# A change to a kernel

A Trainium2 kernel in raw Bass. Each change is traced through the code before it is run; then its result is given, and at the end why.

## The inputs

From the reference program:

~~~python
kernel_name = 'mk_flamingo_gated_d4_seqx_r8_1a2d3a'
~~~

The reference program's inputs, by name, type and shape:

~~~text
x: float32 [128, 64, 128]
ctx_768: float32 [128, 64, 96]
mask_BxS2_bk0: bool [128, 64]
mask_BxS2_bf1: bool [128, 64]
g_xattn: float32 [4]
g_ffn: float32 [4]
L0_xattn_W_q: float32 [128, 512]
L0_xattn_W_k: float32 [96, 512]
L0_xattn_W_v: float32 [96, 512]
L0_xattn_W_o: float32 [512, 128]
L0_xattn_b_o: float32 [128]
L0_ffn_sim_matrix: float32 [128, 16]
L0_ffn_gates: float32 [16]
L0_ffn_q_proj: float32 [16, 128, 64]
L0_ffn_k_proj: float32 [16, 128, 64]
L0_ffn_v_proj: float32 [16, 128, 64]
L0_ffn_o_proj: float32 [16, 64, 128]
L1_xattn_Wq: float32 [128, 512]
L1_xattn_Wk: float32 [96, 512]
L1_xattn_Wv: float32 [96, 512]
L1_xattn_Wo: float32 [512, 128]
L1_xattn_bo: float32 [128]
L1_ffn_w_freq_real: float32 [128, 128]
L1_ffn_w_freq_imag: float32 [128, 128]
L1_ffn_bias: float32 [128]
L2_xattn_Wq: float32 [128, 128]
L2_xattn_bq: float32 [128]
L2_xattn_Wk: float32 [96, 128]
L2_xattn_bk: float32 [128]
L2_xattn_Wv: float32 [96, 128]
L2_xattn_bv: float32 [128]
L2_xattn_Wo: float32 [128, 128]
L2_xattn_bo: float32 [128]
L2_ffn_gate_w: float32 [32, 128]
L2_ffn_gate_bias: float32 [32]
L2_ffn_expert_gate: float32 [32, 64, 128]
L2_ffn_expert_up: float32 [32, 64, 128]
L2_ffn_expert_down: float32 [32, 128, 64]
L2_ffn_shared_gate: float32 [128, 128]
L2_ffn_shared_up: float32 [128, 128]
L2_ffn_shared_down: float32 [128, 128]
L3_xattn_g_norm: float32 [128]
L3_xattn_null_kv: float32 [2, 64]
L3_xattn_Wq: float32 [128, 1024]
L3_xattn_Wkv: float32 [96, 2048]
L3_xattn_Wout: float32 [1024, 128]
L3_xattn_g_out: float32 [128]
L3_ffn_U1: float32 [128, 32]
L3_ffn_V1: float32 [32, 512]
L3_ffn_b1: float32 [512]
L3_ffn_U2: float32 [512, 32]
L3_ffn_V2: float32 [32, 128]
L3_ffn_b2: float32 [128]
~~~

## The kernel

This version passes the check below. Parts that the changes do not touch are left out, as marked.

~~~python
import concourse.bass as bass
from concourse import mybir
from contextlib import ExitStack
import numpy as np
FP = mybir.dt.float32
FR = mybir.dt.float32r
U8 = mybir.dt.uint8
ALU = mybir.AluOpType
ACT = mybir.ActivationFunctionType
AX = mybir.AxisListType
P = 128
S = 64
D = 128
DC = 96
TG = 4
GT = TG * P
HP = 8
DH = 64
# ... lines 19 to 29 left out
class Chip:
    def __init__(self, nc, ctx):
        self.nc, self.ctx, self.own, self.w = nc, ctx, [], {}
    def sbuf(self, name, shape, dt=FP):
        return self.ctx.enter_context(self.nc.sbuf_tensor(name, shape, dt))
# ... lines 35 to 46 left out
    def carve(self, area=None):
        at = [0]
        area = self.work if area is None else area
        def take(shape):
            n = int(np.prod(shape))
# ... lines 52 to 59 left out
        return take
def setup(c, d):
    nc = c.nc
    V, A, T, G = nc.vector, nc.scalar, nc.tensor, nc.gpsimd
    def res(name, shape, dt=FP):
        t = c.sbuf(name, shape, dt)
        c.w[name] = t
        return t
    ntile = c.ntile
    res("x", [P, ntile, D])
    res("ident", [P, P])
    res("tg", [P, 8])
    early = c.early = res("early", [P, 8 * 4 * D + NE0 * QKV + NE0 * DH // P * D])
    at = [0]
    def place(name, shape, parts=P):
        n = int(np.prod(shape))
        t = early[0:parts, at[0]:at[0] + n]
        c.w[name] = t if len(shape) == 1 else t.rearrange("p (a b) -> p a b", b=shape[-1])
        at[0] += n
    for n in ("l0", "l1"):
        place(n + "_wq", [4 * D]), place(n + "_wk", [4 * D], DC), place(n + "_wv", [4 * D], DC), place(n + "_wo", [4, D])
    place("l0f_w", [NE0 * QKV]), place("l0f_o", [NE0 * DH // P, D])
    at[0] = 0
    place("l2f_g", [W2N]), place("l2f_u", [W2N]), place("l2f_d", [W2N // P, D])
    res("l3_wq", [P, 8 * D])
    res("l3_wk", [DC, 8 * D])
    res("l3_wv", [DC + 1, 8 * D])
    res("l3_wo", [P, 8, D])
    res("l2_wq", [P, D]), res("l2_wk", [DC, D]), res("l2_wve", [DC, 2, DH]), res("l2_wo", [P, D])
    for n in ("l2_wq", "l2_wk", "l2_wo"):
        c.w[n] = c.w[n][:, :]
    c.w["l2_wve"] = c.w["l2_wve"][:, :, :]
    for n in ("l3_wq", "l3_wk", "l3_wv"):
        c.w[n] = c.w[n][:, :]
    c.w["l3_wo"] = c.w["l3_wo"][:, :, :]
    res("l2_bcol", [P, 3])
    res("rows", [P, 6, D])
    res("hm4", [P, 4])
    res("nkcol", [P, 1])
    res("nvcol", [P, 1])
# ... lines 100 to 106 stand in the diff
    res("l0f_sim", [P, NE0])
    res("dup", [P, P])
    res("l0f_sig", [P, NE0])
    res("causal", [P, P])
    res("iota16", [P, NE0])
    res("l2f_wr", [P, NE2])
    res("l2f_bias", [P, NE2])
    res("tri4", [P, 4, 4])
    res("ones", [P, P])
    res("simsq", [P, NE0]), res("simn2", [P, NE0])
    c.boot = Boot(c, d)
class Boot:
    def __init__(self, c, d):
        self.c, self.d = c, d
        self.xv = d["x"].rearrange("(n p) c -> p n c", p=P)
        sem = lambda n: c.sem("boot_" + n)
        self.wk, self.wq, self.wv, self.wo, self.x0, self.x1, self.x2, self.xr, self.ctx, self.ctx1 = (
            sem(n) for n in ("wk", "wq", "wv", "wo", "x0", "x1", "x2", "xr", "ctx", "ctx1"))
        self.ident, self.tg, self.gates, self.rows, self.null, self.rest = (sem(n) for n in ("ident", "tg", "gates", "rows", "null", "rest"))
        self.consts, self.squares, self.simn, self.clipped, self.power, self.tanh, self.exp, self.sig, self.rows_ready = (
            sem(n) for n in ("consts", "squares", "simn", "clipped", "power", "tanh", "exp", "sig", "rows_ready"))
        w = c.w
        self.nulls = [(w["l3_wo"], d["l3_wo"]), (w["nvcol"][:, :], d["nvcol"]), (w["gncol"][:, :], d["gncol"]),
                      (w["l3_wq"], d["l3_wq"]), (w["nkcol"][:, :], d["nkcol"])]
        self.others = [(w[n], d[n]) for n in ("l0f_w", "l0f_o")]
        self.others += [(w["dup"][:, :], d["dup"]), (w["causal"][:, :], d["causal"]), (w["iota16"][:, :], d["iota16"])]
        self.others += [(w[n], d[n]) for n in ("l1_wq", "l1_wk", "l1_wv", "l1_wo")]
        self.others += [(w[n], d[n]) for n in ("l2_wq", "l2_wk", "l2_wve", "l2_wo", "l3_wk", "l3_wv")]
        self.others += [(w["hm4"][:, :], d["hm4"]), (w["l2_bcol"][:, :], d["l2_bcol"]), (w["l3f_b1"][:, :], d["l3f_b1"]),
                        (w["l3f_u1"][:, :], d["l3f_u1"]), (w["l3f_v1"][:, :], d["l3f_v1"]),
                        (w["l3f_u2"][:, :, :], d["l3f_u2"]), (w["l3f_v2"][:, :], d["l3f_v2"]),
                        (w["l2f_wr"][:, :], d["l2f_wr"]), (w["l2f_bias"][:, :], d["l2f_bias"]), (w["tri4"][:, :, :], d["tri4"])]
    def rows_of(self, lo, hi):
        return self.c.w["x"][:, lo:hi, :], self.xv[:, lo:hi, :]
    def sync_first(self, sp):
        c, d = self.c, self.d
        sp.dma_start(*self.rows_of(0, TG)).then_inc(self.x0, 16)
        sp.dma_start(c.ctx01[0:DC, 0, :], d["ctxT"][:, 0:GT]).then_inc(self.ctx, 16)
        sp.dma_start(c.w["ident"][:, :], d["ident"]).then_inc(self.ident, 16)
        sp.dma_start(*self.rows_of(TG, 2 * TG)).then_inc(self.x1, 16)
        sp.dma_start(c.ctx01[0:DC, 1, :], d["ctxT"][:, GT:2 * GT]).then_inc(self.ctx1, 16)
    def sync_second(self, sp):
        c, d, n = self.c, self.d, self.c.ntile
        sp.dma_start(c.w["rows"][:, :, :], d["rows"]).then_inc(self.rows, 16)
# ... lines 151 to 163 left out
        c, d, A = self.c, self.d, self.c.nc.scalar
# ... lines 165 to 167 left out
        c, A = self.c, self.c.nc.scalar
# ... lines 169 to 184 left out
        c, T = self.c, self.c.nc.tensor
# ... lines 186 to 192 left out
    def vector_rows(self, ve):
        c, V = self.c, self.c.nc.vector
        ve.wait_ge(self.rows, 16)
        ve.wait_ge(self.tanh, 1)
        for row, gate in ((0, 0), (1, 1), (2, 5), (3, 2), (4, 7), (5, 3)):
            last = V.tensor_scalar(c.w["rows"][:, row, :], c.w["rows"][:, row, :], c.w["tg"][:, gate:gate + 1], None, ALU.mult)
# ... lines 199 to 213 left out
class Norm:
# ... lines 215 to 261 left out
    def bias(self, pool, g):
        c, G = self.c, self.c.nc.gpsimd
        pool.wait_ge(self.ready, g + 1)
        G.tensor_tensor(self.xg(g), self.xg(g), bc(c.w["rows"][:, self.bias_row, :], 1, TG), ALU.add).then_inc(self.biased, 1)
    def pool(self, pool, g):
        for r in range(self.n):
            self.rstd(pool, g, r)
        if self.bias_row is not None:
            self.bias(pool, g)
# ... lines 271 to 301 left out
def split_low(c, low, x, high):
    return c.nc.vector.tensor_tensor(low, x, high.bitcast(FP), ALU.subtract)
def product3(c, out, lhs, rhs):
    (lh, ll), (rh, rl) = lhs, rhs
    T = c.nc.tensor
    T.matmul(out, lh, rh, start=True, stop=False)
    T.matmul(out, lh, rl, start=False, stop=False)
    return T.matmul(out, ll, rh, start=False, stop=True)
# ... lines 310 to 317 left out
def need(eng, sem, v):
    if not isinstance(v, int) or v > 0:
        eng.wait_ge(sem, v)
# ... lines 321 to 334 left out
def wide_attention(c, d, layer, boot=None):
    nc = c.nc
    V, A, T, G = nc.vector, nc.scalar, nc.tensor, nc.gpsimd
# ... lines 338 to 349 left out
    hn, hT = c.hn, w([GT])
    cs = w([GT])
    keys_area = c.carve(c.early) if null else w
    kT, qT = [w([NJ, 2 * TG * SW]) for _ in range(2)], [keys_area([NJ, GT]) for _ in range(2)]
# ... lines 354 to 360 left out
    ch, cl = [r([GT]) for _ in range(2)], [r([GT]) for _ in range(2)]
    vh, vl = [r([TG, 3, S]) for _ in range(2)], [r([TG, 3, S]) for _ in range(2)]
    nhq = 1 if null else 2
    hh, hl = [r([GT]) for _ in range(nhq)], [r([GT]) for _ in range(nhq)]
# ... lines 365 to 368 left out
    if null:
        y = w([TG, D])
        fst, fmv, frstd = w([TG, 6]), w([TG, 2]), w([TG])
    jobs = [c.ps[:, 0, :], c.ps[:, 1, :]]
    ps_s = c.ps[:, 2:4, :].rearrange("p s (j k) -> p (s j) k", k=P)[:, :, 0:SW]
    ps_t = c.ps[:, 4, :].rearrange("p (j q) -> p j q", q=P)
    value_bank = lambda t: c.ps[:, 0 if t == 1 else 4, :]
    ps_o = c.ps[:, 5:7, 0:NJ * S].rearrange("p b (j q) -> p b j q", q=S)
    acc = c.ps[:, 7, :].rearrange("p (t c) -> p t c", c=D)
# ... lines 378 to 381 left out
    ht_full, ht_out, hq_high, hq_low, high, low = (sem(n) for n in ("ht_full", "ht_out", "hq_high", "hq_low", "high", "low"))
    v_full, v_done, k_full, k_done, q_full, q_done = (sem(n) for n in ("v_full", "v_done", "k_full", "k_done", "q_full", "q_done"))
    s_ready, s_read, max_ready, sub_ready, exp_ready = (sem(n) for n in ("s", "s_read", "max", "sub", "exp"))
    sum_ready, rec_ready, p_ready, pt_ready, pt_out = (sem(n) for n in ("sum", "rec", "p", "pt", "pt_out"))
# ... lines 386 to 409 left out
    with nc.Block() as block:
        @block.sync
        def _(sp):
            def load(dst, s, un):
                sp.dma_start(dst[0:DC, :], d["ctxT"][:, bass.ds(un.g * GT, GT)]).then_inc(s, 16)
# ... lines 415 to 421 left out
            def body(it, last):
                for u in range(2):
                    un = Unit(it, u, passes)
                    if not (u == 1 and isinstance(it, int) and it == units // 2 - 2):
                        sp.wait_ge(low, un.k + 3)
# ... lines 427 to 438 left out
        def _(pool):
            def split(un, raw=cs):
                if raw is cs:
                    pool.wait_ge(cs_in, (un.k - 1) * 16)
                G.tensor_tensor(ch[un.u][0:DC, :], raw[0:DC, :], c.zero[0:DC, 0:GT], ALU.add).then_inc(high, 1)
                pool.wait_ge(high, un.k + 1)
                G.tensor_tensor(cl[un.u][0:DC, :], raw[0:DC, :], ch[un.u][0:DC, :].bitcast(FP), ALU.subtract).then_inc(low, 1)
            def split_rows(g, i):
                pool.wait_ge(hq_high, g + 1)
                G.tensor_tensor(hl[i], hT, hh[i].bitcast(FP), ALU.subtract).then_inc(hq_low, 1)
            def spread(un, part):
                pool.wait_ge((high, low)[part], un.k + 1)
# ... lines 451 to 455 left out
            def scale_probs(n, un, t):
                pool.wait_ge(rec_ready, n + 1)
                G.tensor_tensor(pn[t % 2], pr[t % 2][:, :, 0:S], bc(rec[t % 2], 2, S), ALU.mult).then_inc(p_ready, 1)
# ... lines 459 to 463 left out
            def add(g):
                pool.wait_ge(fin_y, g + 1)
                G.tensor_tensor(y, y, bc(c.w["rows"][:, 5, :], 1, TG), ALU.mult).then_inc(fin_yg, 1)
# ... lines 467 to 484 left out
            def body(it, last):
                for u in range(2):
                    for t in range(TG):
# ... lines 488 to 519 left out
                        if t == 2 and not null and not prior and u == 0:
                            if boot:
                                pool.wait_ge(boot.rows_ready, 1)
                            norm.bias(pool, 0), norm.bias(pool, 1)
                        if t == 2 and not null and not last:
                            norm.bias(pool, un.k + 2)
# ... lines 526 to 533 left out
        def _(te):
# ... lines 535 to 555 left out
            def scores(n, un, t):
                need(te, sub_ready, n)
                te.sem_inc(scores_begun, 1)
                for j in range(NJ):
                    for b in range(2):
                        for e in range(2):
                            rows, cols = slice(e * DH, e * DH + DH), slice(t * P + b * S, t * P + b * S + S)
                            keys = slice((2 * t + b) * SW, (2 * t + b + 1) * SW)
                            last = T.matmul(ps_s[b * S:b * S + S, (e ^ b) * NJ + j, :], qT[un.u][rows, j, cols], kT[un.u][rows, j, keys],
                                            start=True, stop=True)
                last.then_inc(s_ready, 1)
            def attend(t):
                te.sem_inc(attend_begun, 1)
                for j in range(NJ):
                    for b in range(2):
                        for s in range(2):
                            e = s ^ b
                            rows = slice(s * S, s * S + S)
                            last = T.matmul(ps_o[e * DH:e * DH + DH, b, j, :], vp[t % 2][rows, e, j, :], ptT[rows, j, b * S:b * S + S],
                                            start=True, stop=True)
                last.then_inc(o_ready, 1)
            def project(n, un, t):
                te.wait_ge(ot_out, n + 1)
                if t == 0 and un.p == 0:
                    need(te, acc_out if null else added, un.g)
# ... lines 581 to 586 left out
            te.wait_ge(low, 1)
# ... lines 588 to 606 left out
            te.wait_ge(low, 2)
# ... lines 608 to 624 left out
            def step(it, u, t, last):
                un, n = Unit(it, u, passes), it * 8 + (4 * u + t)
                end = last and u == 1
                te.wait_ge(p_ready, n + 1)
                need(te, pt_out, n)
# ... lines 630 to 646 left out
                if t < 2 or not end:
# ... lines 648 to 650 left out
                    if boot and isinstance(it, int) and it == 0 and u == 0 and t == 3:
                        te.wait_ge(sub_ready, n + 2)
                        boot.tensor(te, c.ps[:, 3, S:S + NE0])
# ... lines 654 to 660 left out
                if has_target(u, t, last):
# ... lines 662 to 666 left out
                    if t == 2:
                        te.wait_ge(low, target.k + 1)
# ... lines 669 to 679 left out
        def _(act):
            def take_key(un, j, bank):
                act.wait_ge(k_full, un.k * 4 + j + 1)
                A.activation(kT[un.u][:, j, :].rearrange("p (c k) -> p c k", k=SW)[:, :, 0:S], jobs[bank].rearrange("p (c k) -> p c k", k=S),
                             ACT.Copy).then_inc(k_done, 1)
            def take_query(un, j, bank):
                act.wait_ge(q_full, un.k * 4 + j + 1)
                A.activation(qT[un.u][:, j, :], jobs[bank], ACT.Copy).then_inc(q_done, 1)
            def take_values(n, t, src):
                act.wait_ge(v_full, n + 1)
                A.activation(vp[t % 2].rearrange("p e j c -> p (e j c)"), src, ACT.Copy).then_inc(v_done, 1)
            def take_hT(g):
                act.wait_ge(ht_full, g + 1)
                need(act, hq_low, g)
                A.activation(hT, c.ps[:, 4, :], ACT.Copy).then_inc(ht_out, 1)
            def rows_high(g, i):
                act.wait_ge(ht_out, g + 1)
                A.activation(hh[i], hT, ACT.Copy).then_inc(hq_high, 1)
# ... lines 698 to 700 left out
            def mask_rows(un):
                tiles = mask[:, bass.ds(un.g * TG, TG), :]
                A.activation(nm[un.u][:, :, 0:S], tiles, ACT.Copy, bias=NEG, scale=-NEG).then_inc(nm_ready, 1)
            def weights_high(dst, src, parts):
                for p in range(passes):
                    cols = slice(p * HP * DH, (p + 1) * HP * DH)
                    A.activation(dst[0:parts, cols], src[:, cols], ACT.Copy).then_inc(w_high, 1)
# ... lines 708 to 713 left out
            A.activation(ch[0][0:DC, :], c.ctx01[0:DC, 0, :], ACT.Copy).then_inc(high, 1)
# ... lines 715 to 720 left out
            if null:
                for i in range(2):
                    last_row = slice(DC, DC + 1)
                    ones = bc(c.w["ones"][last_row, :], 1, TG * 3 * S // P)
                    A.activation(vh[i][last_row, :, :, :].rearrange("c t b k -> c (t b k)").rearrange("c (n k) -> c n k", k=P), ones, ACT.Copy,
                                 scale=-1.0)
                    A.activation(vl[i][last_row, :, :, :].rearrange("c t b k -> c (t b k)").rearrange("c (n k) -> c n k", k=P), ones, ACT.Copy,
                                 scale=0.0)
                    A.activation(kT[i].rearrange("p j (c k) -> p j c k", k=SW)[:, :, :, S],
                                 bc(c.w["nkcol"][:, 0:1].broadcast_to((P, 2 * TG)), 1, NJ), ACT.Copy)
                    A.activation(nm[i][:, :, S], c.zero[:, 0:TG], ACT.Copy).then_inc(edges, 1)
# ... lines 732 to 736 left out
            A.activation(ch[1][0:DC, :], c.ctx01[0:DC, 0 if null else 1, :], ACT.Copy).then_inc(high, 1)
# ... lines 738 to 751 left out
            def body(it, last):
                for u in range(2):
                    for t in range(TG):
# ... lines 755 to 757 left out
                        A.activation(ptT.rearrange("p j q -> p (j q)"), c.ps[:, 4, :], ACT.Copy).then_inc(pt_out, 1)
# ... lines 759 to 763 left out
                        if null:
                            A.activation(oT.rearrange("p j b q -> p b j q"), ps_o, ACT.Identity, bias=c.w["nvcol"][:, 0:1]).then_inc(ot_out, 1)
                        else:
                            A.activation(oT.rearrange("p j b q -> p b j q"), ps_o, ACT.Copy).then_inc(ot_out, 1)
                        if masked and t == 0 and not end:
                            need(act, s_read, n)
# ... lines 770 to 778 left out
                        if null and t == 0 and u == 0 and not (isinstance(it, int) and it == 0):
                            act.wait_ge(acc_ready, un.g)
                            need(act, added, un.g - 1)
                            A.activation(y.rearrange("p t c -> p (t c)"), c.ps[:, 7, :], ACT.Copy).then_inc(acc_out, 1)
# ... lines 783 to 788 left out
            if null:
                act.wait_ge(acc_ready, c.ngroup)
                act.wait_ge(added, c.ngroup - 1)
                A.activation(y.rearrange("p t c -> p (t c)"), c.ps[:, 7, :], ACT.Copy).then_inc(acc_out, 1)
        @block.vector
        def _(ve):
            def shift(n, un, t):
# ... lines 796 to 798 left out
                need(ve, exp_ready, n - 1)
# ... lines 800 to 808 left out
            def sums(n, t):
                ve.wait_ge(exp_ready, n + 1)
                need(ve, p_ready, n - 1)
# ... lines 812 to 835 left out
            def weights_low(i, dst, high_part, src, parts):
                for p in range(passes):
                    cols = slice(p * HP * DH, (p + 1) * HP * DH)
                    ve.wait_ge(w_high, i * passes + p + 1)
                    V.tensor_tensor(dst[0:parts, cols], src[:, cols], high_part[0:parts, cols].bitcast(FP), ALU.subtract).then_inc(w_low, 1)
            def context_low(un):
                ve.wait_ge(high, un.k + 1)
                V.tensor_tensor(cl[un.u][0:DC, :], c.ctx01[0:DC, 0 if null else un.k, :], ch[un.u][0:DC, :].bitcast(FP),
                                ALU.subtract).then_inc(low, 1)
# ... lines 845 to 869 left out
            def body(it, last):
                for u in range(2):
                    for t in range(TG):
# ... lines 873 to 887 left out
                        if t < 2 or not end:
                            if boot and isinstance(it, int) and it == 0 and u == 0 and t == 3:
                                ve.wait_ge(s_ready, n + 3)
                                boot.vector_second(ve, c.ps[:, 3, S:S + NE0])
# ... lines 892 to 930 left out
def narrow_attention(c, d):
    nc = c.nc
    V, A, T, G = nc.vector, nc.scalar, nc.tensor, nc.gpsimd
# ... lines 934 to 939 left out
    hn, hT = c.hn, w([GT])
    ctx = [w([GT]) for _ in range(2)]
    qT = [w([GT]) for _ in range(2)]
    kz = [w([4, GT]) for _ in range(2)]
# ... lines 944 to 946 left out
    kst = w([GT])
# ... lines 948 to 950 left out
    ps_t, ps_j = c.ps[:, 0, :].rearrange("p (j q) -> p j q", q=P), c.ps[:, 1, :]
    ps_s = c.ps[:, 2:6, :].rearrange("p r (m k) -> p (r m) k", k=P)[:, :, 0:S]
    ps_o, ps_ot = c.ps[:, 6, 0:NH * W9].rearrange("p (h i) -> p h i", i=W9), c.ps[:, 6, 256:256 + P]
    acc = c.ps[:, 7, :].rearrange("p (t c) -> p t c", c=D)
# ... lines 955 to 972 left out
    with nc.Block() as block:
        @block.sync
        def _(sp):
            def load(un):
                sp.dma_start(ctx[un.u][0:DC, :], d["ctxT"][:, bass.ds(un.k * GT, GT)]).then_inc(ctx_in[un.u], 16)
# ... lines 978 to 993 left out
        def _(pool):
            def scale_rows(g):
# ... lines 996 to 998 left out
                G.tensor_tensor(hn, norm.xg(g), bc(c.mv[:, :, 0], 2, D), ALU.subtract).then_inc(centred, 1)
                pool.wait_ge(centred, g - 1)
                G.tensor_tensor(hn, hn, bc(c.rstd[:, 0:TG], 2, D), ALU.mult).then_inc(norm.ready, 1)
            def add_bias(g):
                pool.wait_ge(norm.ready, g + 1)
                pool.sem_inc(bias_begun, 1)
                G.tensor_tensor(norm.xg(g), norm.xg(g), bc(c.w["rows"][:, 3, :], 1, TG), ALU.add).then_inc(norm.biased, 1)
# ... lines 1006 to 1010 left out
            norm.bias(pool, 0), norm.rstd(pool, 1)
            clamp_above(0, 0)
            norm.bias(pool, 1)
# ... lines 1014 to 1029 left out
        def _(te):
# ... lines 1031 to 1036 left out
            def queries(un):
                T.matmul(ps_j, wq, hT, start=True, stop=True).then_inc(q_full, 1)
# ... lines 1039 to 1048 left out
            def scores(n, un, t):
                need(te, sub_ready, n)
                for b in range(2):
                    cols = slice(t * P + b * S, t * P + b * S + S)
                    for r in range(4):
                        rows = slice(32 * r, 32 * r + 32)
                        last = T.matmul(ps_s[b * S:b * S + S, 4 * r:4 * r + 4, :], qT[un.u][rows, cols], kz[un.u][rows, :, cols],
                                        start=True, stop=True)
                last.then_inc(s_ready, 1)
            def turn_probs(n, t, half):
                te.wait_ge(exp_ready, n + 1)
                need(te, pt_out, 2 * n + half)
# ... lines 1061 to 1067 left out
            def project(n, un, t):
                te.wait_ge(ot_out, n + 1)
                if t == 0:
                    need(te, added, un.k)
# ... lines 1072 to 1074 left out
            def weigh(n, un, t):
                te.wait_ge(pt_out, 2 * n + 2)
                need(te, ot_out, n)
                te.wait_ge(v_out, un.k * 2 + 2)
                for j in range(NJ):
                    for b in range(2):
                        half = slice(b * S, b * S + S)
# ... lines 1082 to 1086 left out
            T.matmul(c.ps[:, 6, 0:D], bvb, wo, start=True, stop=True).then_inc(row_full, 1)
# ... lines 1088 to 1142 left out
        def _(act):
            def take_turned(un):
                act.wait_ge(ht_full, un.k + 1)
                A.activation(hT, ps_j, ACT.Copy).then_inc(ht_out, 1)
            def take_queries(un):
                act.wait_ge(q_full, un.k + 1)
                A.activation(qT[un.u], ps_j, ACT.Identity, bias=c.w["l2_bcol"][:, 0:1]).then_inc(q_out, 1)
            def take_first_keys(un):
                act.wait_ge(k_full, un.k + 1)
                for m in range(4):
                    last = A.activation(kz[un.u][:, m, :], ps_j, ACT.Identity, bias=bk4[:, m:m + 1], scale=c.w["hm4"][:, m:m + 1])
                last.then_inc(k_out, 1)
            def take_keys(un):
                act.wait_ge(k_full, un.k + 1)
                need(act, kz_in, (un.k - 2) * SPREAD)
                A.activation(kst, ps_j, ACT.Identity, bias=c.w["l2_bcol"][:, 1:2]).then_inc(k_out, 1)
            def take_values(un, e):
                rows = slice(e * S, e * S + S)
                act.wait_ge(v_full, un.k + 1)
                A.activation(vz[un.u][rows, :, :, e, 0:HD], ps_j[rows, :].rearrange("p (s j d) -> p s j d", s=2 * TG, d=HD),
                             ACT.Copy).then_inc(v_out, 1)
            def take_probs(n, t, half):
                act.wait_ge(pt_ready, 2 * n + half + 1)
                A.activation(ptT[t % 2][:, 4 * half:4 * half + 4, :].rearrange("p j q -> p (j q)"), c.ps[:, 0, :], ACT.Copy).then_inc(pt_out, 1)
            def take_out(n, t):
                act.wait_ge(ot_ready, n + 1)
                A.activation(oT[t % 2], ps_ot, ACT.Copy).then_inc(ot_out, 1)
# ... lines 1170 to 1202 left out
        def _(ve):
            def shift(n, t):
                ve.wait_ge(s_ready, n + 1)
                need(ve, exp_ready, n - 1)
# ... lines 1207 to 1212 left out
            def normalise(n, t):
                ve.wait_ge(pv_ready, n + 1)
                need(ve, ot_ready, n - 1)
# ... lines 1216 to 1226 left out
            for u in range(2):
                for e in range(2):
                    for rows in range(2):
                        lo = HD if e == rows else 0
                        last = V.memset(vz[u][rows * S:rows * S + S, :, :, e, lo:W9], float(e == rows))
            last.then_inc(ones_in, 1)
            ve.wait_ge(row_full, 1)
            V.scalar_tensor_tensor(out=c.w["rows"][:, 3, :], in0=c.ps[:, 6, 0:D], scalar=c.w["tg"][:, 2:3], in1=c.w["rows"][:, 3, :],
# ... lines 1235 to 1267 left out
def spectral(c, d):
    nc = c.nc
    V, A, T, G = nc.vector, nc.scalar, nc.tensor, nc.gpsimd
    n = c.ngroup
    w = c.carve()
    xT = [w([GT]) for _ in range(2)]
    gc, mean = w([D]), w([P])
    st, mv, rstd = [w([TG, 6]) for _ in range(2)], [w([TG, 2]) for _ in range(2)], [w([TG]) for _ in range(2)]
    ps_t, acc, ps_g = [c.ps[:, i, :] for i in range(2)], [c.ps[:, 2 + i, :] for i in range(2)], c.ps[:, 4, 0:D]
# ... lines 1277 to 1282 left out
    with nc.Block() as block:
        @block.gpsimd
        def _(pool):
            def deviation(g):
                r = rstd[g % 2]
                pool.wait_ge(moments, g + 1)
                need(pool, added, g - 1)
# ... lines 1290 to 1294 left out
            def bias(g):
                pool.wait_ge(added, g + 1)
                G.tensor_tensor(xg(g), xg(g), bc(c.w["rows"][:, 2, :], 1, TG), ALU.add).then_inc(biased, 1)
            G.memset(mean, 1.0 / D).then_inc(mean_in, 1)
            deviation(0), deviation(1)
            for g in range(n):
                if g + 2 < n:
                    deviation(g + 2)
                bias(g)
# ... lines 1304 to 1306 left out
        def _(te):
            def turn(g):
                need(te, t_out, g - 1)
# ... lines 1310 to 1317 left out
            for g in range(n):
                te.wait_ge(t_out, g + 1)
                need(te, added, g - 1)
                for t in range(TG):
                    last = T.matmul(acc[g % 2][:, t * D:(t + 1) * D], xT[g % 2][:, t * P:(t + 1) * P], gc, start=True, stop=True)
# ... lines 1323 to 1325 left out
        @block.scalar
        def _(act):
            for g in range(n):
                act.wait_ge(t_ready, g + 1)
                need(act, y_ready, g - 1)
                A.activation(xT[g % 2], ps_t[g % 2], ACT.Copy).then_inc(t_out, 1)
        @block.vector
        def _(ve):
            def take_moments(g):
                need(ve, scale_ready, g - 1)
                for t in range(TG):
                    last = V.bn_stats(st[g % 2][:, t, :], c.w["x"][:, g * TG + t, :])
                last.then_inc(bn, 1)
                ve.wait_ge(bn, g + 1)
                V.memset(c.pause[:, 0:1], 0.0)
                for t in range(TG):
                    last = V.bn_aggr(mv[g % 2][:, t, :], st[g % 2][:, t, :])
                last.then_inc(moments, 1)
            take_moments(0)
            ve.wait_ge(gc_full, 1)
            V.tensor_tensor(gc, c.w["l1f_g"][:, :], ps_g, ALU.subtract).then_inc(gc_in, 1)
            take_moments(1)
            for g in range(n):
                if g + 2 < n:
                    take_moments(g + 2)
                if g == n - 2:
                    ve.wait_ge(biased, 1)
                    nxt.take_moments(ve)
                ve.wait_ge(y_ready, g + 1)
                ve.wait_ge(scale_ready, g + 1)
                for t in range(TG):
                    x = c.w["x"][:, g * TG + t, :]
                    last = V.scalar_tensor_tensor(out=x, in0=acc[g % 2][:, t * D:(t + 1) * D], scalar=rstd[g % 2][:, t:t + 1], in1=x,
                                                  op0=ALU.mult, op1=ALU.add)
                last.then_inc(added, 1)
                if g == n - 2:
                    nxt.scale(ve)
def low_rank(c, d):
    nc = c.nc
    V, A, T, G = nc.vector, nc.scalar, nc.tensor, nc.gpsimd
# ... lines 1366 to 1376 stand in the diff
    t_ready, t_out, p_ready, p_out, h_ready, h_out, q_ready, q_out, y_ready, added, stored = (
        sem(s) for s in ("t", "t_out", "p", "p_out", "h", "h_out", "q", "q_out", "y", "added", "stored"))
    def xg(g):
        return c.w["x"][:, g * TG:(g + 1) * TG, :]
    with nc.Block() as block:
        @block.sync
        def _(sp):
            out = d["out"].rearrange("(n p) c -> p n c", p=P)
            for g in range(n):
                sp.wait_ge(added, g + 1)
                sp.dma_start(out[:, g * TG:(g + 1) * TG, :], xg(g)).then_inc(stored, 16)
            sp.wait_ge(stored, 16 * n)
        @block.gpsimd
        def _(pool):
            def deviation(g):
                r = rstd[g % 2]
                pool.wait_ge(moments, g + 1)
                G.tensor_tensor(r, mv[g % 2][:, :, 1], c.w["eps"][:, 0:TG], ALU.add).then_inc(eps_added, 1)
                pool.wait_ge(eps_added, g + 1)
                G.tensor_tensor(r, r, c.w["half"][:, 0:TG], ALU.pow).then_inc(scale_ready, 1)
            def bias(g):
                pool.wait_ge(ready, g + 1)
                G.tensor_tensor(xg(g), xg(g), bc(c.w["rows"][:, 4, :], 1, TG), ALU.add).then_inc(biased, 1)
            for g in range(n):
                if g + 1 < n:
                    deviation(g + 1)
                bias(g)
        @block.tensor
        def _(te):
            def turn(g):
                te.wait_ge(ready, g + 1)
                need(te, t_out, g)
                for t in range(TG):
                    last = T.transpose(ps_t[:, t * P:(t + 1) * P], hn[g % 2][:, t, :], c.w["ident"][:, :])
                last.then_inc(t_ready, 1)
# ... lines 1412 to 1424 stand in the diff
                need(te, q_out, g)
                for j in range(4):
                    last = T.matmul(ps_q[j * R:(j + 1) * R, :], u2[:, j, :], hid[:, j, :], start=True, stop=True)
                last.then_inc(q_ready, 1)
            def finish(g):
                te.wait_ge(q_out, g + 1)
                need(te, added, g)
                for t in range(TG):
                    last = T.matmul(acc[:, t * D:(t + 1) * D], up[:, t * P:(t + 1) * P], v2[:, :], start=True, stop=True)
                last.then_inc(y_ready, 1)
            for i in range(-4, n):
                if 0 <= i:
                    finish(i)
                if 0 <= i + 1 < n:
                    lower_again(i + 1)
                if 0 <= i + 2 < n:
                    widen(i + 2)
                if 0 <= i + 3 < n:
                    lower(i + 3)
                if i + 4 < n:
                    turn(i + 4)
        @block.scalar
        def _(act):
            def take_hT(g):
                act.wait_ge(t_ready, g + 1)
                need(act, p_ready, g)
                A.activation(hT, ps_t, ACT.Copy).then_inc(t_out, 1)
# ... lines 1452 to 1463 stand in the diff
                        gelu(i + 2, j)
                if 0 <= i + 3 < n:
                    take_low(i + 3)
                if i + 4 < n:
                    take_hT(i + 4)
        @block.vector
        def _(ve):
            def take_moments(g):
                need(ve, scale_ready, g - 1)
                for t in range(TG):
                    last = V.bn_stats(st[g % 2][:, t, :], c.w["x"][:, g * TG + t, :])
                last.then_inc(bn, 1)
                ve.wait_ge(bn, g + 1)
                V.memset(c.pause[:, 0:1], 0.0)
                for t in range(TG):
                    last = V.bn_aggr(mv[g % 2][:, t, :], st[g % 2][:, t, :])
                last.then_inc(moments, 1)
            def scale(g):
                ve.wait_ge(scale_ready, g + 1)
                need(ve, t_ready, g - 1)
                for t in range(TG):
                    last = V.tensor_scalar(hn[g % 2][:, t, :], c.w["x"][:, g * TG + t, :], mv[g % 2][:, t, 0:1], rstd[g % 2][:, t:t + 1],
                                           ALU.subtract, ALU.mult)
                last.then_inc(ready, 1)
            def take_up(g):
                ve.wait_ge(q_ready, g + 1)
                need(ve, y_ready, g)
                V.tensor_copy(up, ps_q).then_inc(q_out, 1)
            def add(g):
                ve.wait_ge(y_ready, g + 1)
                ve.wait_ge(biased, g + 1)
                V.scalar_tensor_tensor(out=xg(g), in0=acc.rearrange("p (t c) -> p t c", c=D),
                                       scalar=c.w["tg"][:, 7:8], in1=xg(g), op0=ALU.mult, op1=ALU.add).then_inc(added, 1)
            for i, s in enumerate((bn, moments, eps_added, scale_ready, ready)):
                V.memset(c.marks[:, i:i + 1], 0.0).then_inc(s, 1)
            for i in range(-4, n):
                if i + 5 < n:
                    take_moments(i + 5)
                if 0 < i + 4 < n:
                    scale(i + 4)
                if 0 <= i + 1 < n:
# ... lines 1505 to 1507 left out
def experts(c, d):
    nc = c.nc
    V, A, T, G = nc.vector, nc.scalar, nc.tensor, nc.gpsimd
# ... lines 1511 to 1515 left out
    hT = [w([GT]), w([GT])]
    r = c.carve(c.parts)
    hTh, hTl = [r([GT]), r([GT])], [r([GT]), r([GT])]
    wgh, wgl, wuh, wul = (r([W2N]) for _ in range(4))
    sg, aT = [w([GT]), w([GT])], [w([GT]), w([GT])]
    wT, wb = [w([GT]), w([GT])], [w([GT]) for _ in range(WR)]
# ... lines 1522 to 1525 left out
    ps_g, ps_u = (tuple(c.ps[:, i + j, :] for j in range(2)) for i in (0, 2))
    acc, ps_x = (c.ps[:, 6, :], c.ps[:, 4, :]), c.ps[:, 7, :]
    FIRST = 4 * P
    pieces = (slice(0, FIRST), slice(FIRST, W2N))
# ... lines 1530 to 1534 left out
    high_ready, low_ready, w_high, w_low = sem("high"), sem("low"), sem("w_high"), sem("w_low")
    wb_in, rows_in = [sem(f"wb{i}") for i in range(WR)], sem("rows")
    rows = [nc.dram_tensor(f"expert_rows{i}", [NE2, GT], FP).ap() for i in range(2)]
# ... lines 1538 to 1542 left out
    with nc.Block() as block:
        @block.sync
        def _(sp):
            def spread(g, u):
                sp.wait_ge(x_out, g * 3 + 3)
                sp.dma_start(rows[u], wT[u][0:NE2, :]).then_inc(rows_in, 16)
                sp.wait_ge(rows_in, g * 16 + 16)
                for j in range(NR):
                    if not (isinstance(g, int) and g == 0 and j < WR):
                        sp.wait_ge(a_ready, g * NB + (j - WR + 1) if j >= WR else g * NB + (j - WR))
                    for e in range(2):
                        sp.dma_start(wb[j % WR][e * I2:(e + 1) * I2, :],
                                     rows[u][2 * j + e:2 * j + e + 1, :].broadcast_to((I2, GT))).then_inc(wb_in[j % WR], 16)
# ... lines 1556 to 1566 left out
        def _(te):
# ... lines 1568 to 1573 left out
            def router(g, u):
                te.wait_ge(x_out, g * 3 + 1)
                for t in range(TG):
                    last = T.matmul(ps_x[:, t * NE2:(t + 1) * NE2], hT[u][:, t * P:(t + 1) * P], c.w["l2f_wr"][:, :],
# ... lines 1578 to 1584 left out
            def gate_up(g, u, j):
# ... lines 1586 to 1590 left out
                cols = slice(j * P, (j + 1) * P)
                product3(c, ps_g[b], (wgh[:, cols], wgl[:, cols]), (hTh[u], hTl[u]))
                product3(c, ps_u[b], (wuh[:, cols], wul[:, cols]), (hTh[u], hTl[u])).then_inc(gu_ready, 1)
            def down(g, u, j):
                m, b = at(g, u, j)
                te.wait_ge(a_ready, m + 1)
                if j == 0:
                    need(te, added, g)
                for t in range(TG):
                    last = T.matmul(acc[u][:, t * D:(t + 1) * D], aT[b][:, t * P:(t + 1) * P], c.w["l2f_d"][:, j, :],
# ... lines 1601 to 1622 left out
        def _(act):
            def take_hT(g, u):
                act.wait_ge(x_ready, g * 3 + 1)
                A.activation(hT[u], ps_x, ACT.Copy).then_inc(x_out, 1)
# ... lines 1627 to 1633 left out
            def take_weights(g, u):
                act.wait_ge(x_ready, g * 3 + 3)
                A.activation(wT[u][0:NE2, :], ps_x[0:NE2, :], ACT.Copy).then_inc(x_out, 1)
            act.sem_inc(added, 1)
            act.wait_ge(c.l2f_in, 48)
            for cols in pieces:
                A.activation(wgh[:, cols], c.w["l2f_g"][:, cols], ACT.Copy).then_inc(w_high, 1)
                A.activation(wuh[:, cols], c.w["l2f_u"][:, cols], ACT.Copy).then_inc(w_high, 1)
# ... lines 1642 to 1657 left out
        def _(ve):
# ... lines 1659 to 1745 left out
            def split(g, u):
                ve.wait_ge(x_out, g * 3 + 1)
                split_high(c, hTh[u], hT[u]).then_inc(high_ready, 1)
                ve.wait_ge(high_ready, g + 1)
                split_low(c, hTl[u], hT[u], hTh[u]).then_inc(low_ready, 1)
            def weights_low(i):
                for k, (low, high, name) in enumerate(((wgl, wgh, "l2f_g"), (wul, wuh, "l2f_u"))):
                    ve.wait_ge(w_high, 2 * i + k + 1)
                    split_low(c, low[:, pieces[i]], c.w[name][:, pieces[i]], high[:, pieces[i]]).then_inc(w_low, 1)
# ... lines 1755 to 1762 left out
            def body(g, u, last_pair):
# ... lines 1764 to 1785 left out
                V.scalar_tensor_tensor(out=xg, in0=acc[u].rearrange("p (t c) -> p t c", c=D), scalar=c.w["tg"][:, 6:7], in1=xg,
# ... lines 1787 to 1795 left out
def gated_attention(c, d):
    nc = c.nc
    V, A, T, G = nc.vector, nc.scalar, nc.tensor, nc.gpsimd
# ... lines 1799 to 1801 left out
    hn, hT = c.hn, [w([GT]) for _ in range(2)]
    hw = [w([2, GT]) for _ in range(NHW)]
    wide, split = [w([2, GT]) for _ in range(NW)], [w([2, GT]) for _ in range(NM)]
    qk, kT, v2, vd = w([GT]), w([GT]), w([GT]), w([TG, P])
    sm, ex, pn, pT = w([TG, P]), w([TG, P]), w([TG, P]), w([TG, P])
    mixed = [w([2, GT]) for _ in range(NM)]
    rwT, rw = [w([GT]) for _ in range(2)], [w([TG, NE0]) for _ in range(2)]
# ... lines 1809 to 1815 left out
    ps_q, ps_v = [c.ps[:, i, :] for i in range(2)], [c.ps[:, 2 + i, :] for i in range(2)]
    ps_s, ps_m, ps_a, acc = (c.ps[:, 4 + i, :] for i in range(4))
    dup = c.w["dup"]
    rows = nc.dram_tensor("gate_rows", [n * NE0, GT], FP).ap()
    norm, nxt = Norm(c, "f0_ln", hn), Ahead(c, "f0")
    sem = lambda s: c.sem("f0_" + s)
    ht_full, ht_out, r_ready, r_read, n2_ready, rn_ready, gexp, rw_ready, link, wt_full, wt_out, rows_in = (
        sem(s) for s in ("ht_full", "ht_out", "r", "r_read", "n2", "rn", "gexp", "rw", "link", "wt_full", "wt_out", "rows"))
# ... lines 1824 to 1826 left out
    s_ready, s_read, nmx_ready, exp_ready, rec_ready, p_ready, pt_ready, pt_out, at_ready, mixed_ready, y_ready, added = (
# ... lines 1828 to 1831 left out
    with nc.Block() as block:
        @block.sync
        def _(sp):
            def rows_out(g, u):
                sp.wait_ge(wt_out, g + 1)
                sp.dma_start(rows[bass.ds(g * NE0, NE0), :], rwT[u][0:NE0, :]).then_inc(rows_in, 16)
                sp.wait_ge(rows_in, g * 16 + 16)
            def spread_wide(g, u, p):
                if not (isinstance(g, int) and g == 0 and p < NW):
                    sp.wait_ge(hw_ready, g * NP + (p - NW + 1) if p >= NW else g * NP - (NW - 1 - p))
                sp.dma_start(wide[p % NW], rows[bass.ds(g * NE0 + 2 * p, 2), :].unsqueeze(0).broadcast_to((P, 2, GT))).then_inc(wide_in[p % NW], 16)
            def spread_split(g, u, i):
                if not (isinstance(g, int) and g == 0):
                    sp.wait_ge(mixed_ready, g * NM - (NM - 1 - i))
                for e in range(2):
                    src = rows[bass.ds(g * NE0 + 4 * i, 4), :].rearrange("(j e) k -> e j k", e=2)[e:e + 1, :, :]
                    sp.dma_start(split[i][e * DH:(e + 1) * DH, :, :], src.broadcast_to((DH, 2, GT))).then_inc(split_in, 16)
# ... lines 1849 to 1888 left out
        def _(te):
            def turn(g):
                te.wait_ge(norm.ready, g + 1)
                need(te, wt_out, g)
# ... lines 1893 to 1895 left out
            def router(g, u):
                te.wait_ge(ht_out, g + 1)
                for t in range(TG):
                    last = T.matmul(ps_m[:, t * NE0:(t + 1) * NE0], hT[u][:, t * P:(t + 1) * P], c.w["l0f_sim"][:, :],
# ... lines 1900 to 1906 left out
            def project(g, u, p):
                te.wait_ge(hw_ready, g * NP + p + 1)
                if p == 0:
                    need(te, v2_out, g - 1)
# ... lines 1911 to 1918 left out
            def values(g):
                te.wait_ge(v2_out, g + 1)
                need(te, pt_out, g)
# ... lines 1922 to 1924 left out
            def scores(g):
                te.wait_ge(k_in, g * 16 + 16)
                te.wait_ge(vd_out, g + 1)
                for t in range(TG):
                    cols = slice(t * P, (t + 1) * P)
                    last = T.matmul(ps_s[:, cols], qk[0:DH, cols], kT[0:DH, cols], start=True, stop=True)
                last.then_inc(s_ready, 1)
            def turn_probs(g):
                te.wait_ge(p_ready, g + 1)
# ... lines 1934 to 1936 left out
            def attend(g):
                te.wait_ge(pt_out, g + 1)
                need(te, mixed_ready, g * NM)
# ... lines 1940 to 1942 left out
            def back(g, i):
                te.wait_ge(mixed_ready, g * NM + i + 1)
                if i == 0:
                    need(te, added, g)
# ... lines 1947 to 1952 left out
            def spectrum():
                te.wait_ge(dft_in, 32)
                for out, terms in ((c.ps[:, 4, 0:P], (0, 1)), (c.ps[:, 4, P:2 * P], (1, 2))):
# ... lines 1956 to 1958 left out
            def spectral_weight():
                te.wait_ge(freq_out, 1)
                for i in range(2):
                    last = T.matmul(c.ps[:, 6, 0:P], freq[:, i, :], dft[:, 3 + i, :], start=(i == 0), stop=(i == 1))
# ... lines 1963 to 1997 left out
        def _(act):
            def take_hT(g, u):
                act.wait_ge(ht_full, g + 1)
                A.activation(hT[u], ps_m, ACT.Copy).then_inc(ht_out, 1)
# ... lines 2002 to 2010 left out
            def take_gates(g, u):
                act.wait_ge(wt_full, g + 1)
                A.activation(rwT[u][0:NE0, :], ps_m[0:NE0, :], ACT.Copy).then_inc(wt_out, 1)
            def take_products(g, u):
                act.wait_ge(pair_done, g * NP + NP)
                A.activation(qk, ps_q[u], ACT.Copy).then_inc(qk_out, 1)
                A.activation(v2, ps_v[u], ACT.Copy).then_inc(v2_out, 1)
            def take_values(g):
                act.wait_ge(vd_full, g + 1)
                A.activation(vd.rearrange("p t d -> p (t d)"), ps_s, ACT.Copy).then_inc(vd_out, 1)
            def probs(g):
                act.wait_ge(nmx_ready, g + 1)
                for t in range(TG):
                    last = A.activation(ex[:, t, :], sm[:, t, :], ACT.Exp, bias=nmx[:, t:t + 1], accum_out=esum[:, t:t + 1])
                last.then_inc(exp_ready, 1)
            def take_probs(g):
                act.wait_ge(pt_ready, g + 1)
                A.activation(pT.rearrange("p t q -> p (t q)"), ps_s, ACT.Copy).then_inc(pt_out, 1)
            take_hT(0, 0), squares(0)
            act.wait_ge(freq_full, 1)
            A.activation(freq.rearrange("p n w -> p (n w)"), c.ps[:, 4, 0:2 * P], ACT.Copy).then_inc(freq_out, 1)
# ... lines 2032 to 2034 left out
            A.activation(c.w["l1f_g"][:, :], c.ps[:, 6, 0:P], ACT.Copy).then_inc(spec_out, 1)
# ... lines 2036 to 2052 left out
        def _(ve):
# ... lines 2054 to 2116 left out
            def weight(g, u, p):
# ... lines 2118 to 2120 left out
                V.tensor_tensor(hw[p % NHW], bc(hT[u], 1, 2), wide[p % NW], ALU.mult).then_inc(hw_ready, 1)
# ... lines 2122 to 2132 left out
            def normalise(g):
# ... lines 2134 to 2136 left out
                V.tensor_tensor(pn, ex, bc(rec, 2, P), ALU.mult).then_inc(p_ready, 1)
            def add(g):
                ve.wait_ge(y_ready, g + 1)
                xg = norm.xg(g)
                V.scalar_tensor_tensor(out=xg, in0=acc.rearrange("p (t c) -> p t c", c=D), scalar=c.w["tg"][:, 4:5], in1=xg,
# ... lines 2142 to 2191 left out
def program(nc, d, layers=range(8)):
    ctx = ExitStack()
    with ctx:
# ... lines 2195 to 2197 left out
        c.ps = ctx.enter_context(nc.psum_tensor("ps", [P, 8, 512], FP))
# ... lines 2199 to 2209 left out
        for layer in layers:
            parts = {0: 8 * GT + 12 * P * 2 + 24 * D, 2: 8 * GT + 12 * P * 2 + 24 * D, 5: 4 * GT + 4 * W2N, 6: 6 * GT + 12 * P * 2 + 48 * D}
# ... lines 2212 to 2237 left out
def layouts(i):
    f = np.float32
    ca = np.ascontiguousarray
    a = {}
    nb = i["x"].shape[0]
    a["x"] = i["x"].reshape(nb * S, D)
    a["ctxT"] = ca(i["ctx_768"].reshape(nb * S, DC).T)
    for name, key in (("mask0", "mask_BxS2_bk0"), ("mask1", "mask_BxS2_bf1")):
        m = i[key].reshape(nb // 2, 2, 1, S).transpose(1, 2, 0, 3)
        a[name] = ca(np.broadcast_to(m, (2, S, nb // 2, S)).reshape(P, nb // 2, S))
    rep = lambda v: np.broadcast_to(np.asarray(v).reshape(1, -1), (P, np.asarray(v).size))
    chunks = lambda w: ca(w.reshape(-1, P, w.shape[-1]).transpose(1, 0, 2))
    a["gates"] = ca(rep(np.concatenate([i["g_xattn"], i["g_ffn"]])))
    a["rows"] = ca(np.stack([rep(i[k]) for k in ("L0_xattn_b_o", "L1_xattn_bo", "L1_ffn_bias", "L2_xattn_bo", "L3_ffn_b2",
                                                 "L3_xattn_g_out")], 1))
    kv3 = i["L3_xattn_Wkv"]
    for n, (wq, wk, wv, wo) in (("l0", [i["L0_xattn_W_" + k] for k in "qkvo"]), ("l1", [i["L1_xattn_W" + k] for k in "qkvo"]),
                                ("l3", (i["L3_xattn_Wq"], kv3[:, :kv3.shape[1] // 2], kv3[:, kv3.shape[1] // 2:], i["L3_xattn_Wout"]))):
        a[n + "_wq"], a[n + "_wk"], a[n + "_wo"] = wq, wk, chunks(wo)
        a[n + "_wv"] = wv.reshape(DC, -1, 4, 2, DH).transpose(0, 1, 3, 2, 4).reshape(DC, -1)
    a["l3_wv"] = np.concatenate([a["l3_wv"], np.tile(i["L3_xattn_null_kv"][1], 16)[None]], 0)
    a["l2_wq"], a["l2_wk"], a["l2_wo"] = (i["L2_xattn_W" + k] for k in "qko")
    a["l2_wve"] = i["L2_xattn_Wv"].reshape(DC, 8, 2, 8).transpose(0, 2, 1, 3).reshape(DC, 2, DH)
    a["l2_bcol"] = ca(np.stack([i["L2_xattn_bq"], i["L2_xattn_bk"], i["L2_xattn_bv"]], 1))
    a["gncol"] = ca(i["L3_xattn_g_norm"].reshape(P, 1))
    a["nkcol"] = ca(np.concatenate([i["L3_xattn_null_kv"][0]] * 2).reshape(P, 1))
    a["nvcol"] = ca(np.concatenate([i["L3_xattn_null_kv"][1]] * 2).reshape(P, 1))
    p = np.arange(P)
    a["hm4"] = (p[:, None] // 8 % 4 == np.arange(4)[None, :]).astype(f)
    a["ident"] = np.eye(P, dtype=f)
    a["dup"] = (p[:, None] % DH == p[None, :] % DH).astype(f)
    a["causal"] = np.where((p[:, None] // S == p[None, :] // S) & (p[None, :] <= p[:, None]), 0, NEG).astype(f)
    a["iota16"] = np.broadcast_to(16.0 - np.arange(16, dtype=f), (P, 16)).copy()
    a["tri4"] = np.broadcast_to((np.arange(4)[None, :] < np.arange(4)[:, None]).astype(f), (P, 4, 4)).copy()
    ang = 2 * np.pi * ((p[:, None] * p[None, :]) % P) / P
    cos, sin = np.cos(ang).astype(f), np.sin(ang).astype(f)
    a["dft"] = ca(np.stack([cos, sin, -cos, cos / P, sin / P], 1).astype(f))
    a["wri"] = ca(np.stack([i["L1_ffn_w_freq_real"], i["L1_ffn_w_freq_imag"]], 1))
    a["l0f_w"] = ca(np.concatenate([i[f"L0_ffn_{k}_proj"] for k in "qkv"], 2).transpose(1, 0, 2).reshape(P, NE0 * QKV))
    a["l0f_o"] = chunks(i["L0_ffn_o_proj"].reshape(NE0 * DH, D))
    a["sim"] = i["L0_ffn_sim_matrix"]
    a["gates0"] = ca(rep(i["L0_ffn_gates"]))
    a["l2f_wr"] = ca(i["L2_ffn_gate_w"].T)
    a["l2f_bias"] = ca(rep(i["L2_ffn_gate_bias"]))
    for n, k in (("g", "gate"), ("u", "up")):
        a["l2f_" + n] = ca(np.concatenate([i[f"L2_ffn_expert_{k}"].reshape(NE2 * I2, D), i[f"L2_ffn_shared_{k}"]], 0).T)
# ... lines 2284 to 2290 stand in the diff
def kernel(**inputs):
    import concourse.bacc as bacc
    from concourse.bass_utils import run_bass_kernel_spmd
    arrays = layouts({k: np.asarray(v) for k, v in inputs.items()})
    nc = bacc.Bacc("TRN2", target_bir_lowering=False, num_devices=1)
    d = {n: nc.dram_tensor("in_" + n, a.shape, mybir.dt.from_np(a.dtype), kind="ExternalInput").ap()
         for n, a in arrays.items()}
    d["out"] = nc.dram_tensor("out", arrays["x"].shape, FP, kind="ExternalOutput").ap()
    program(nc, d)
    r = run_bass_kernel_spmd(nc, [{"in_" + n: a for n, a in arrays.items()}], core_ids=[0])
    return r.results[0]["out"].reshape(inputs["x"].shape)
~~~

## The check

Each version is built for the chip and then run in the instruction-level simulator with its race detector on. The run must end, and the outputs must be finite and agree with the reference within bounds. A version can fail by a data race, a semaphore race, a deadlock, NaN or inf, wrong values, a read of memory that it has not written, or a refusal by the build. The simulator fills memory that was never written with NaN and refuses most reads of bytes that still belong to an earlier tile.

## Change 1, to the kernel above

~~~diff
--- before.py
+++ after.py
@@ -100,7 +100,7 @@
     res("gncol", [P, 1])
     res("l1f_g", [P, D])
     c.ctx01 = res("ctx01", [P, 2, GT])
-    res("l3f_u1", [P, P]), res("l3f_v1", [P, P]), res("l3f_u2", [P, 4, 32]), res("l3f_v2", [P, D])
+    res("l3f_u1", [P, P]), res("l3f_v1", [P, 4 * P]), res("l3f_u2", [P, 4, 32]), res("l3f_v2", [P, D])
     res("l3f_b1", [P, 4])
     res("eps", [P, TG])
     res("half", [P, 16])
@@ -1366,11 +1366,11 @@
     n, R = c.ngroup, 32
     w = c.carve()
     hn = [c.hn, w([TG, P])]
-    hT, low, up = w([GT]), w([GT]), w([GT])
+    hT, low, up = w([GT]), w([P]), w([GT])
     hid = w([4, GT])
     st, mv, rstd = [w([TG, 6]) for _ in range(2)], [w([TG, 2]) for _ in range(2)], [w([TG]) for _ in range(2)]
     ps_t, ps_p, ps_q, acc = (c.ps[:, i, :] for i in (0, 1, 2, 3))
-    ps_h = [c.ps[:, 4 + j, :] for j in range(4)]
+    ps_h = c.ps[:, 4:8, :].rearrange("p t (j q) -> p t j q", q=P)
     u1, v1, u2, v2 = (c.w["l3f_" + k] for k in ("u1", "v1", "u2", "v2"))
     sem = lambda s: c.sem("f3_" + s)
     bn, moments, eps_added, scale_ready, ready, biased = (sem(s) for s in ("bn", "moments", "eps", "rstd", "hn", "biased"))
@@ -1412,13 +1412,16 @@
             def lower(g):
                 te.wait_ge(t_out, g + 1)
                 need(te, p_out, g)
-                T.matmul(ps_p, u1[:, :], hT, start=True, stop=True).then_inc(p_ready, 1)
+                for t in range(TG):
+                    last = T.matmul(ps_p[t * R:(t + 1) * R, 0:P], u1[:, 0:R], hT[:, t * P:(t + 1) * P], start=True, stop=True)
+                last.then_inc(p_ready, 1)
             def widen(g):
                 te.wait_ge(p_out, g + 1)
                 need(te, h_out, g * 4)
                 for j in range(4):
-                    rows = slice(j * R, (j + 1) * R)
-                    last = T.matmul(ps_h[j], v1[rows, :], low[rows, :], start=True, stop=True)
+                    for t in range(TG):
+                        rows = slice(t * R, (t + 1) * R)
+                        last = T.matmul(ps_h[:, t, j, :], v1[rows, j * P:(j + 1) * P], low[rows, :], start=True, stop=True)
                 last.then_inc(h_ready, 1)
             def lower_again(g):
                 te.wait_ge(h_out, g * 4 + 4)
@@ -1452,12 +1455,12 @@
             def take_low(g):
                 act.wait_ge(p_ready, g + 1)
                 need(act, h_ready, g)
-                A.activation(low, ps_p, ACT.Copy).then_inc(p_out, 1)
+                A.activation(low, ps_p[:, 0:P], ACT.Copy).then_inc(p_out, 1)
             def gelu(g, j):
                 if j == 0:
                     act.wait_ge(h_ready, g + 1)
                     need(act, q_ready, g)
-                A.activation(hid[:, j, :], ps_h[j], ACT.Gelu_apprx_tanh, bias=c.w["l3f_b1"][:, j:j + 1]).then_inc(h_out, 1)
+                A.activation(hid[:, j, :].rearrange("p (t q) -> p t q", q=P), ps_h[:, :, j, :], ACT.Gelu_apprx_tanh, bias=c.w["l3f_b1"][:, j:j + 1]).then_inc(h_out, 1)
             for i in range(-4, n):
                 for j in range(4):
                     if 0 <= i + 2 < n:
@@ -2284,7 +2287,7 @@
     down = i["L2_ffn_expert_down"].transpose(0, 2, 1).reshape(NE2 * I2, D)
     a["l2f_d"] = chunks(np.concatenate([down, i["L2_ffn_shared_down"].T], 0))
     a["l3f_u1"], a["l3f_v2"] = np.tile(i["L3_ffn_U1"], (1, 4)), np.tile(i["L3_ffn_V2"], (4, 1))
-    a["l3f_v1"] = i["L3_ffn_V1"].reshape(32, 4, P).transpose(1, 0, 2).reshape(P, P)
+    a["l3f_v1"] = np.tile(i["L3_ffn_V1"], (4, 1))
     a["l3f_u2"] = i["L3_ffn_U2"].reshape(4, P, 32).transpose(1, 0, 2)
     a["l3f_b1"] = ca(i["L3_ffn_b1"].reshape(4, P).T)
     return {k: ca(v) for k, v in a.items()}
~~~

### Trace

1. Hunks in order.
   - `l3f_v1` grows from `[P, P]` to `[P, 4 * P]`, resident SBUF.
   - `low` shrinks from 512 to 128 words in the work area. `ps_h` turns from four bank views into one view `[p, t, j, q]` over banks 4 to 7.
   - `lower` becomes four matmuls into partition strips of bank 1, columns 0:128, with `p_ready` on the last.
   - `widen` becomes sixteen matmuls, K = 32, with `h_ready` on the last.
   - `take_low` reads `ps_p[:, 0:P]`. `gelu` reads `ps_h[:, :, j, :]` and writes `hid[:, j, :]` viewed as `p t q`.
   - The host array `l3f_v1` becomes `np.tile(i["L3_ffn_V1"], (4, 1))`.

2. Space. `l3f_v1` goes from 512 to 2048 bytes per partition, so 1536 bytes more stay resident. `low` gives back 1536 bytes, but inside `c.carve()`, whose area is sized in left-out lines. The total cannot be formed from the printed lines. The growth is small, and the carve in `low_rank` itself shrinks. Some risk stays with the unseen total.

3. Who writes the wider `l3f_v1`? `self.others` holds `(w["l3f_v1"][:, :], d["l3f_v1"])`. The DRAM tensor takes its shape from the host array. V1 is `[32, 512]`, as the removed `reshape(32, 4, P)` shows, so tiling gives `[128, 512]`, equal to the tile. It is still one transfer, so DMA increments keep their count. All 512 columns are written before use wherever the old 128 were.

4. `lower`, operands. For t = 0: output `ps_p[0:32, 0:128]`, stationary `u1[:, 0:32]` (K = 128, M = 32), moving `hT[:, 0:128]`. For t = 3: output partitions 96:128, moving `hT[:, 384:512]`. `u1` is U1 tiled four times along columns, so columns 0:32 are U1 whole. Output starts are 0, 32, 64, 96, the legal column tiles. The row group is the full array in all four.

5. Can the four writes into bank 1 collide? The Trainium skill's PSUM page lets different column tiles access one bank on disjoint partitions at the same time; only different row tiles are forbidden. Here the row tile never changes. `start=True` clears bits only on the written quadrant, and no group accumulates. Clean.

6. Handshake of `lower`. At g = 0, `t_out >= 1` and no `p_out` wait. At g = 1, `p_out >= 1`, hence `take_low(0)` has finished reading the bank. At the last g = n-1, `p_out >= n-1`. `p_ready` rises by one per group on the t = 3 matmul, and matmuls start and complete in program order by the skill's TensorE page. `take_hT(g)` needs `p_ready >= g`, so the four reads of `hT` by `lower(g-1)` are over. `take_low` reads columns 0:128 of all 128 partitions, exactly the union of the four strips.

7. `low` now means `low[32t + r, q] = hidden r of token 128t + q`. It is `[P, 128]`, and the activation copies `[P, 128]` into it. Overwrite: `need(act, h_ready, g)` makes `take_low(g)` follow the last matmul of `widen(g-1)`. Fine for g = 0, 1 and n-1 alike.

8. `widen`, operands. j = 0, t = 0: `v1[0:32, 0:128]`, `low[0:32, :]`, output `ps_h[:, 0, 0, :]`, bank 4, columns 0:128. j = 0, t = 1: rows 32:64, bank 5. j = 2, t = 1: rows 32:64, `v1` columns 256:384, bank 5 columns 256:384. j = 3, t = 3: rows 96:128, bank 7 columns 384:512. Both inputs start on the same partition, K = 32, M = 128, N = 128; each output stays in one bank.

9. Do different row tiles ever write one bank? Row tile t is partitions 32t, and the second index of `ps_h` is also t. Bank 4 receives only row tile 0, for j = 0..3; bank 5 only row tile 1; and so on. Neighbouring matmuls (j, 3) and (j+1, 0) go to banks 7 and 4. Had the bank been chosen by j, four row tiles would have shared one; the indexing rules that out.

10. Does the second `start=True` in bank 4 damage the j = 0 result? It clears has-written bits over the bank, not data, and every output is a single matmul with no later add. The four column blocks survive.

11. Can a gelu read banks 4 to 7 while TensorE writes them? Each gelu now touches all four banks. `gelu(g, 0)` waits `h_ready >= g + 1`, raised by the sixteenth matmul; j = 1..3 follow it on ScalarE. `widen(g + 1)` needs `h_out >= 4(g + 1)`, so all four gelus have completed. For g = 1 that is 4; for the last g, 4(n-1). VectorE in this block reads banks 2 and 3 only. The interleaved `take_low` and `take_hT` use banks 1 and 0. No overlap.

12. Gelu shapes. The input is `[P, 4, 128]` with an outer step of 512 words inside the partition, so partitions come from dim 0 alone. The engine-details page of the Trainium skill says one instruction may read several PSUM banks on this chip. The output is `[P, 4, 128]` over contiguous 512 words of `hid[:, j, :]`. The bias is column j, unchanged.

13. Values. `ps_h[m, t, j, q]` sums over r of `V1[r, 128j + m] * low[32t + r, q]`, which is feature 128j + m of token 128t + q. `hid[:, j, 128t + q]` gets it. The old bank j, column 128t + q, held the same quantity, and `lower_again` reads `hid[:, j, :]` against `u2[:, j, :]` as before. `l3f_b1` column j holds features 128j + m. They match.

14. Guard on `hid`: `need(act, q_ready, g)` at j = 0 still precedes all four writes, and `lower_again(g)` waits `h_out >= 4g + 4`. Increment counts stay at four per group, so no wait is left unmet and the schedule of the loop is unchanged. The shifted carve offsets after `low` stay non-overlapping, since the allocator hands out by size.

15. Forecast. The riskiest new access is the set of four row tiles writing concurrently in `widen`; `ps_h[:, t, j, :]` closes it by giving each row tile its own bank. The multi-bank gelu read is closed by `need(te, h_out, g * 4)`. The only thing left open is the unseen SBUF total with 1536 more bytes. The version is expected to pass.

Verdict before the run: it passes the check (chance of passing: 91 in 100).

### Result

The version passed the check. It also gave the right result on a Trainium2 chip.

## Why change 1 passed

A near version failed with a data race:

~~~text
PsumBankConflict: PSUM bank conflict (core 0): Activation READ(ps) and the earlier PE WRITE(ps) both use PSUM bank 4, partitions 0-31, and nothing orders them: the earlier instruction is PE instruction #20578 and engine Activation is only synchronized with PE instructions through #20569.
Prior Instruction I-18408 :  PE Matmult out=[dt.float32@ps_set+2432:[[4096, 128], [1, 128]]] in=[dt.float32@work8_set+1024:[[26112, 32], [1, 128]], dt.float32@l3f_v1_set+384:[[512, 32], [1, 128]]] start_tensor_calc=True stop_tensor_calc=True tile_size=(32, 128) tile_position=(0, 0) 
[cut]
~~~

From that version to this one:

~~~diff
--- before.py
+++ after.py
@@ -1423,5 +1423,5 @@
                         rows = slice(t * R, (t + 1) * R)
                         last = T.matmul(ps_h[:, t, j, :], v1[rows, j * P:(j + 1) * P], low[rows, :], start=True, stop=True)
-                    last.then_inc(h_ready, 1)
+                last.then_inc(h_ready, 1)
             def lower_again(g):
                 te.wait_ge(h_out, g * 4 + 4)
@@ -1455,9 +1455,9 @@
             def take_low(g):
                 act.wait_ge(p_ready, g + 1)
-                need(act, h_ready, g * 4)
+                need(act, h_ready, g)
                 A.activation(low, ps_p[:, 0:P], ACT.Copy).then_inc(p_out, 1)
             def gelu(g, j):
-                act.wait_ge(h_ready, g * 4 + j + 1)
                 if j == 0:
+                    act.wait_ge(h_ready, g + 1)
                     need(act, q_ready, g)
                 A.activation(hid[:, j, :].rearrange("p (t q) -> p t q", q=P), ps_h[:, :, j, :], ACT.Gelu_apprx_tanh, bias=c.w["l3f_b1"][:, j:j + 1]).then_inc(h_out, 1)
~~~

Each `gelu` now reads `ps_h[:, :, j, :]`, one block in every bank from 4 to 7, while `widen` fills those banks one j after another. The weak place is therefore the first gelu of a group. `last.then_inc(h_ready, 1)` stands after all sixteen matmuls, and `act.wait_ge(h_ready, g + 1)` lets `gelu(g, 0)` start only then. `need(te, h_out, g * 4)` holds the next group's writes back until all four gelus are done.

The near version incremented after each j and waited for `g * 4 + j + 1`. That covers the bytes of block j, but not the banks, into which later blocks were still being written. The message's PE write is at word 2432 = 4 * 512 + 3 * 128 with v1 offset 384, so it is j = 3, t = 0 in bank 4. It is matmul 12 of the group counted from 0. If the numbers count matmuls singly, #20569 is nine earlier, matmul 3, the last of j = 0; the read is then likely `gelu` with j = 0.

The deciding rule is in the message and the Trainium skill's PSUM page: two engines need an order per bank and quadrant, even on disjoint columns. Giving each row tile its own bank through t also satisfies that page's rule on row tiles.

The trace in hindsight. The forecast was right. Step 11 decided it: sixteen matmuls before `h_ready`, and `h_out` at 4 for g = 1. Step 15 is incomplete: `need(te, h_out, g * 4)` guards only the next group's writes, while the near version broke within one group, which the `h_ready` wait of step 11 closes. Step 9 separately closes the row-tile risk. Step 2's SBUF total and step 14's claim that the "allocator hands out by size" rested on left-out lines; the passing run settles both for this build. The chip run gave the right result, which agrees with the value mapping of step 13.

To carry over. When a matmul output is re-laid so that one ScalarE read spans several PSUM banks, check that its wait covers every TensorE write to those banks and quadrants, not just the columns read. Check also that concurrent row tiles write different banks or different quadrants.
